# A change to a kernel

A Trainium2 kernel in raw Bass. Each change is traced through the code before it is run; then its result is given, and at the end why.

## The inputs

From the reference program:

~~~python
kernel_name = 'mk_conv_preact_d2_conv_nhwc384_r2_5b3025'
~~~

The reference program's inputs, by name, type and shape:

~~~text
x: float32 [16, 56, 56, 192]
L0_conv_A: float32 [192, 192]
L0_conv_Bm: float32 [192, 192]
L0_conv_Cm: float32 [192, 192]
L0_conv_ln1_w: float32 [192]
L0_conv_ln1_b: float32 [192]
L0_conv_ln2_w: float32 [192]
L0_conv_ln2_b: float32 [192]
L0_conv_W1: float32 [192, 768]
L0_conv_b1: float32 [768]
L0_conv_W2: float32 [768, 192]
L0_conv_b2: float32 [192]
L1_conv_qkv_w: float32 [576, 192]
L1_conv_qkv_b: float32 [576]
L1_conv_proj_w: float32 [192, 192]
L1_conv_proj_b: float32 [192]
L1_conv_rpb_table: float32 [169, 12]
~~~

## The kernel

This version passes the check below. Parts that the changes do not touch are left out, as marked.

~~~python
from contextlib import ExitStack
import numpy as np
import concourse.bass as bass
from concourse import mybir
fp32 = mybir.dt.float32
f32r = mybir.dt.float32r
ALU = mybir.AluOpType
ACT = mybir.ActivationFunctionType
AX = mybir.AxisListType
IMGS, SIDE, C = 16, 56, 192
WS = 7
CELLS = SIDE // WS
WINS = CELLS * CELLS
T = WS * WS
# ... lines 15 to 17 left out
HEADS, HD = 12, 16
P = 128
CB = C - P
JP = HEADS // 2
NT = IMGS // 2
TPC = 4
CHUNKS = NT // TPC
NTOK = TPC * P
FT = HID // P
# ... lines 27 to 30 left out
UP = CELLS // 2
# ... lines 32 to 34 left out
def upto(engine, semaphore, count):
    if isinstance(count, int) and count <= 0:
        return
    engine.wait_ge(semaphore, count)
def build(nc, x, A, Bm, Cm, ln1, ln2, W1, b1, W2, b2,
          qkvT, qkv_b, projT, proj_b, rpb, image_mean, identity, onehot, shift_mask, out):
    top = ExitStack()
    def sem(name):
        return top.enter_context(nc.semaphore(name))
    with top:
        x1_cells = nc.dram_tensor("x1_cells", [CROW, IMGS, CROW, T, C], fp32).ap()
        gn2_rows = nc.dram_tensor("gn2_rows", [IMGS, 2, C], fp32).ap()
        TH = P // GROUPS
        def keep(name, shape):
            return top.enter_context(nc.sbuf_tensor(name, shape, fp32))
        ident = keep("ident", [P, P])
        img_mean = keep("img_mean", [P, 2])
        neg_half = keep("neg_half", [P, TPC])
# ... lines 53 to 61 stand in the diff
                return (a_hi, da), (a_hi, dl), (a_lo, da), (b_hi, db), (b_lo, db)
        with ExitStack() as ctx:
            def sb(name, shape, dt=fp32, where=ctx):
                return where.enter_context(nc.sbuf_tensor(name, shape, dt))
            def ps(name, shape, where=ctx):
# ... lines 67 to 73 stand in the diff
            b1f = sb("b1f", [P, FT])
            hbias = sb("hbias", [P, 2])
            s_w = sem("weights_loaded")
            WEIGHT_LOADS = 11
            with ExitStack() as pre:
                XS = 3
                xs = [sb(f"xs{b}", [P, T, C], where=pre) for b in range(XS)]
# ... lines 81 to 92 left out
                ps_g, ps_h = ps("ps_g0", [P, 512], where=pre), ps("ps_h0", [P, 512], where=pre)
# ... lines 94 to 101 left out
                block = pre.enter_context(nc.Block())
                @block.sync
                def _(sp):
# ... lines 105 to 109 left out
                def _(act):
                    for dst, src in ((ident[:, :], identity), (img_mean[:, :], image_mean),
                                     (raw_2[:, :, :], W2.rearrange("(f p) n -> p f n", p=P)),
                                     (b2b[:, :], b2.partition_broadcast(P)),
                                     (l1[:, :, :], ln1), (l2[:, :, :], ln2), (b1c[:, :], b1)):
                        act.dma_start(dst, src).then_inc(s_w, 16)
                    for raw, src in ((raw_B, Bm), (raw_A, A), (raw_C, Cm), (raw_1, W1)):
                        act.dma_start(raw[:, :, :], src.rearrange("(k p) n -> p k n", p=P)).then_inc(s_w, 16)
# ... lines 118 to 124 stand in the diff
                    pool.memset(acc_x[:, :, :], 0.0)
                    pool.memset(acc_x2[:, :, :], 0.0)
                    pool.memset(neg_half[:, :], -0.5).then_inc(s_i0, 1)
                    pool.wait_ge(s_i0, 1)
# ... lines 129 to 136 stand in the diff
                                       neg_half[:, :].rearrange("p (a b) -> p a b", a=2), ALU.pow).then_inc(s_pow, 1)
                @block.vector
                def _(dve):
                    fold = [0]
                    def link(ins):
                        fold[0] += 1
                        ins.then_inc(s_fold, 1)
                        dve.wait_ge(s_fold, fold[0])
                    for k in range(NT):
                        if k == NT // 2:
                            dve.wait_ge(s_w, 16 * WEIGHT_LOADS)
                            for t in range(2):
                                dve.tensor_scalar(fold_B[:, t, :], raw_B[:, t, :], l1[:, t, 0:1], None, ALU.mult)
                                last = dve.tensor_scalar(fold_1[:, t, :], raw_1[:, t, :], l2[:, t, 0:1], None,
                                                         ALU.mult)
# ... lines 152 to 158 left out
                    link(dve.tensor_tensor(pm[:, 0, :], st[:, :, 1], st[:, :, 4], ALU.add))
                    link(dve.tensor_tensor(sq[:, 0, :], st[:, :, 1], st[:, :, 1], ALU.mult))
                    link(dve.tensor_tensor(sq[:, 1, :], st[:, :, 4], st[:, :, 4], ALU.mult))
                    link(dve.tensor_tensor(sq[:, 0, :], sq[:, 0, :], sq[:, 1, :], ALU.add))
                    link(dve.tensor_tensor(sq[:, 1, :], st[:, :, 2], st[:, :, 5], ALU.add))
                    link(dve.scalar_tensor_tensor(out=pm[:, 1, :], in0=sq[:, 1, :], scalar=1.0 / per,
                                                  in1=sq[:, 0, :], op0=ALU.mult, op1=ALU.add))
                    dve.wait_ge(s_sum, 1)
                    dve.tensor_copy(hbias[:, 0:1], ps_g[:, 0:1])
                    dve.tensor_copy(hbias[0:CB, 1:2], ps_g[0:CB, 1:2])
                    link(dve.tensor_tensor(b1f[:, :], ps_g[:, 8:8 + FT], b1c[:, :], ALU.add))
                    dve.wait_ge(s_sum, 2)
                    sums = ps_h[:, 0:8].rearrange("p (a h q) -> p a h q", a=2, h=2)
                    link(dve.tensor_scalar(gmean[:, :, :], sums[:, 0], 0.5, None, ALU.mult))
                    link(dve.tensor_tensor(gtab[:, 1, :, :], gmean[:, :, :], gmean[:, :, :], ALU.mult))
                    dve.scalar_tensor_tensor(out=gvar[:, :, :], in0=sums[:, 1], scalar=0.5,
                                             in1=gtab[:, 1, :, :], op0=ALU.mult, op1=ALU.subtract).then_inc(s_tab, 1)
                    dve.wait_ge(s_tab, 1)
                    link(dve.tensor_scalar(gvar[:, :, :], gvar[:, :, :], GN_EPS, None, ALU.add))
                    dve.wait_ge(s_pow, 1)
                    link(dve.tensor_tensor(gtab[:, 1, :, :], gmean[:, :, :], gtab[:, 0, :, :], ALU.mult))
# ... lines 180 to 182 left out
                    for a, tab in enumerate((R1, M1)):
                        last = dve.tensor_copy(tab[:, :, :].rearrange("p k (g e) -> p (k g) e", e=CG),
                                               ps_g[:, 256 * a:256 * (a + 1)].unsqueeze(2)
# ... lines 186 to 188 left out
                def _(pe):
                    pe.wait_ge(s_w, 16 * WEIGHT_LOADS)
                    rows = (P, CB)
                    for m in range(2):
                        for t in range(2):
                            pe.matmul(ps_g[0:rows[m], m:m + 1], raw_B[0:rows[t], t, P * m:P * m + rows[m]],
                                      l1[0:rows[t], t, 1:2], start=(t == 0), stop=(t == 1))
                    for f in range(FT):
                        for t in range(2):
                            last = pe.matmul(ps_g[:, 8 + f:9 + f], raw_1[0:rows[t], t, P * f:P * (f + 1)],
                                             l2[0:rows[t], t, 1:2], start=(t == 0), stop=(t == 1))
                    last.then_inc(s_sum, 1)
                    pe.wait_ge(s_fold, 7)
                    for a in range(2):
                        for h in range(2):
                            last = pe.matmul(ps_h[:, 4 * a + 2 * h:4 * a + 2 * h + 2],
# ... lines 205 to 207 left out
                    for a in range(2):
                        for h in range(2):
                            last = pe.matmul(ps_g[:, 256 * a + P * h:256 * a + P * (h + 1)],
                                             gwide[:, 4 * a + 2 * h:4 * a + 2 * h + 2, :].rearrange("p q w -> p (q w)"),
                                             ident[:, :], start=True, stop=True)
                    last.then_inc(s_sum, 1)
            xt = [sb(f"xt{b}", [P, TPC, C]) for b in range(2)]
            res = [sb(f"res{b}", [P, TPC, C]) for b in range(2)]
            xn = [sb(f"xn{b}", [P, TPC, C]) for b in range(2)]
            x1 = [sb(f"x1{b}", [P, TPC, C]) for b in range(2)]
            xn_hi = [sb(f"xn_hi{b}", [P, 2, NTOK], f32r) for b in range(2)]
# ... lines 219 to 224 stand in the diff
            g_hi, g_lo = (sb(name, [P, FT, NTOK], f32r) for name in ("g_hi", "g_lo"))
            LO_DVE, LO_POOL = (0, 1, 4, 5), (2, 3)
            x1sq = sb("x1sq", [P, TPC, C])
            s6a, s6b = sb("s6a", [P, TPC, 6]), sb("s6b", [P, TPC, 6])
# ... lines 229 to 234 stand in the diff
            ps_o = ps("ps_o", [P, 2, 512])
            def tok(t):
                return t[:, :, 0:2 * C]
            def tok_tile(t, k):
                return t[:, k // 2, (k % 2) * C:(k % 2 + 1) * C]
            def two(t):
                return t[:, :, :].rearrange("p (a b) c -> p a (b c)", b=2)
            s_init = sem("init_done")
# ... lines 243 to 254 stand in the diff
            s_w2a, s_w2 = sem("mlp_first_half_summed"), sem("mlp_summed")
            s_xa, s_x1a, s_xb, s_x1 = (sem("x1_first_half_upper"), sem("x1_first_half_ready"),
                                       sem("x1_second_half_upper"), sem("x1_ready"))
            s_sq, s_acc1, s_acc2 = sem("x1_squared"), sem("x1_accumulated"), sem("x1_squares_accumulated")
            s_st = [sem(f"x1_stored{b}") for b in range(2)]
            STORES = 16 * 2 * (TPC + 3)
# ... lines 261 to 268 left out
            def there(n):
                return not isinstance(n, int) or 0 <= n < STEPS
            block = ctx.enter_context(nc.Block())
            @block.sync
            def _(sp):
                def slot(t, c):
                    n = CHUNKS * t + c
                    if there(n + 2):
                        upto(sp, s_res, n + 1)
                        sp.dma_start(xt[c][:, :, :],
                                     x[TPC * c:TPC * (c + 1), :, bass.ds(t + 1, 1), :]
                                     .rearrange("k p t c -> p k (t c)")).then_inc(s_x[c], 16)
                    if there(n - 1):
# ... lines 282 to 285 left out
                        sp.wait_ge(s_x1, n)
                        for q in range(2):
                            imgs = slice(2 * TPC * d + q, 2 * TPC * (d + 1), 2)
                            base = q * WINS
                            rows, cols = bass.ds(1 - a, CELLS), bass.ds(1 - b, CELLS)
                            row, col = bass.ds(CELLS + 1 - a, 1), bass.ds(CELLS + 1 - b, 1)
                            parts = [(x1[d][base:base + WINS, k, :],
                                      x1_cells[rows, imgs.start + 2 * k, cols, bass.ds(u, 1), :]
                                      .rearrange("r w t c -> r w (t c)")) for k in range(TPC)]
                            parts += [(x1[d][base:base + CELLS, :, :],
                                       x1_cells[row, imgs, cols, bass.ds(u, 1), :]
                                       .rearrange("r k w t c -> (r w) k (t c)")),
                                      (x1[d][base:base + WINS:CELLS, :, :],
                                       x1_cells[rows, imgs, col, bass.ds(u, 1), :]
# ... lines 300 to 303 left out
                            for src, dst in parts:
                                sp.dma_start(dst, src).then_inc(s_st[d], 16)
# ... lines 306 to 309 left out
            def _(act):
                act.wait_ge(s_init, 1)
                def upper_parts(hi, full):
                    act.activation(hi[:, 0, :], full[:, 0, :], ACT.Copy)
                    return act.activation(hi[0:CB, 1, :], full[0:CB, 1, :], ACT.Copy)
                def slot(t, c):
                    n = CHUNKS * t + c
                    if there(n + 1):
# ... lines 318 to 330 stand in the diff
                            if f == 0:
                                upto(act, s_w2, n)
                            elif f >= 4:
                                act.wait_ge(s_gld, len(LO_DVE) * n + LO_DVE.index(f - 4) + 1)
                            act.activation(gF[f % 4][:, :], ps_g[:, f % 2, :], ACT.Gelu,
                                           bias=b1f[:, f:f + 1]).then_inc(s_gelu, 1)
                            for g in range(max(f - 1, 0), f + (f == FT - 1)):
                                act.wait_ge(s_gelu, FT * n + g + 1)
                                act.activation(g_hi[:, g, :], gF[g % 4][:, :], ACT.Copy).then_inc(s_gh, 1)
                    if there(n + 2):
# ... lines 341 to 346 stand in the diff
                for c in range(2):
                    pool.memset(h_hi[c][:, :, :].bitcast(fp32), 0.0)
                    last = pool.memset(h_lo[c][:, :].bitcast(fp32), 0.0)
# ... lines 350 to 355 stand in the diff
                        upto(pool, s_x1, n)
# ... lines 357 to 365 stand in the diff
                            pool.tensor_tensor(g_lo[:, f, :], gF[f % 4][:, :], g_hi[:, f, :], ALU.subtract)\
                                .then_inc(s_glp, 1)
# ... lines 368 to 373 stand in the diff
                        upto(pool, s_acc2, n - 1)
                        upto(pool, s_acc1, n - 1)
                        pool.tensor_tensor(x1sq[:, :, :], x1[d][:, :, :], x1[d][:, :, :], ALU.mult).then_inc(s_sq, 1)
                        a = acc_x[:, TPC * d:TPC * (d + 1), :]
                        pool.tensor_tensor(a, a, x1[d][:, :, :], ALU.add).then_inc(s_acc1, 1)
                        pool.wait_ge(s_sq, n)
                        a = acc_x2[:, TPC * d:TPC * (d + 1), :]
                        pool.tensor_tensor(a, a, x1sq[:, :, :], ALU.add).then_inc(s_acc2, 1)
# ... lines 382 to 395 stand in the diff
                    dve.tensor_tensor(x1[b][:, tiles, :], ps_o[:, :, 0:C], res[b][:, tiles, :],
                                      ALU.add).then_inc(partial, 1)
                    dve.wait_ge(partial, count)
                    return dve.tensor_tensor(x1[b][:, tiles, :], ps_o[:, :, C:2 * C], x1[b][:, tiles, :], ALU.add)
                def slot(t, c):
                    n = CHUNKS * t + c
                    if there(n + 2):
                        dve.wait_ge(s_x[c], 16 * (t + 2))
                        upto(dve, s_t1, n + 1)
                        r = slice(TPC * c, TPC * (c + 1))
                        dve.tensor_tensor(xn[c][:, :, :], xt[c][:, :, :], R1[:, r, :], ALU.mult).then_inc(s_gs, 1)
# ... lines 407 to 421 stand in the diff
                            last = dve.bn_stats(s6a[:, k, :], xn[c][:, k, :])
                        last.then_inc(s_st1, 1)
                        dve.wait_ge(s_w, 16 * WEIGHT_LOADS)
                        dve.wait_ge(s_st1, n + 3)
                        for k in range(TPC):
# ... lines 427 to 444 stand in the diff
                            dve.tensor_tensor(g_lo[:, f, :], gF[f % 4][:, :], g_hi[:, f, :], ALU.subtract)\
                                .then_inc(s_gld, 1)
                    if there(n + 1):
                        d = 1 - c
                        dve.wait_ge(s_cm, n + 2)
                        for k in range(TPC):
                            last = dve.bn_stats(s6b[:, k, :], tok_tile(ps_r, k))
                        last.then_inc(s_st2, 1)
                        dve.wait_ge(s_w, 16 * WEIGHT_LOADS)
                        dve.wait_ge(s_st2, n + 2)
                        for k in range(TPC):
# ... lines 456 to 461 stand in the diff
                        lower_parts(xn_hi[c], xn_lo[c], ps_h).then_inc(s_xl, 1)
                    if there(n + 1):
# ... lines 464 to 475 stand in the diff
                            dve.wait_ge(s_acc2, n - 1)
                            dve.wait_ge(s_st[c], STORES * t)
                        x1_half(c, 0, s_xa, n + 1).then_inc(s_x1a, 1)
                slots(dve, slot)
            @block.tensor
            def _(pe):
                pe.wait_ge(s_init, 1)
                def transposes(dst, src):
                    for k in range(TPC):
                        pe.transpose(dst[:, 0, P * k:P * (k + 1)], src[:, k, 0:P], ident[:, :])
                    for k in range(TPC):
                        last = pe.transpose(dst[0:CB, 1, P * k:P * (k + 1)], src[:, k, P:C], ident[:, :])
                    return last
                def second_layer(half):
                    for k in (2 * half, 2 * half + 1):
                        for f in range(FT):
                            both = (ps_o[:, k % 2, 0:2 * C], g_hi, w2[:, f, :, :].rearrange("p a c -> p (a c)"))
                            upper = (ps_o[:, k % 2, 0:C], g_lo, w2[:, f, 0, :])
                            terms = (upper, both) if f == FT - 1 else (both, upper)
                            for i, (dst, g, w) in enumerate(terms):
                                last = pe.matmul(dst, g[:, f, P * k:P * (k + 1)], w,
                                                 start=(f == 0 and i == 0), stop=(f == FT - 1 and i == 1))
                    return last
                def slot(t, c):
                    n = CHUNKS * t + c
                    if there(n + 1):
# ... lines 502 to 512 stand in the diff
                        upto(pe, s_gelu, FT * n)
                        transposes(ps_g, yb).then_inc(s_t2, 1)
                    if there(n - 1):
                        pe.wait_ge(s_x1a, n)
                        second_layer(1).then_inc(s_w2, 1)
                    if there(n):
                        pe.wait_ge(s_yl, n + 1)
                        for f in range(FT):
                            if f >= 2:
                                pe.wait_ge(s_gelu, FT * n + f - 1)
                            terms = W_1.terms(y_hi, y_lo, slice(P * f, P * (f + 1)))
                            for k, (w, v) in enumerate(terms):
                                last = pe.matmul(ps_g[:, f % 2, :], w, v, start=(k == 0), stop=(k == len(terms) - 1))
                            last.then_inc(s_w1, 1)
                    if there(n + 1):
                        d = 1 - c
                        pe.wait_ge(s_hl, n + 2)
                        upto(pe, s_y, n + 1)
                        upto(pe, s_rsum, n + 1)
                        for k in range(TPC):
                            terms = W_C.terms(h_hi[d], h_lo[d], slice(0, C), lambda v: v[:, P * k:P * (k + 1)])
                            for i, (w, v) in enumerate(terms):
                                last = pe.matmul(tok_tile(ps_r, k), v, w, start=(i == 0), stop=(i == len(terms) - 1))
                        last.then_inc(s_cm, 1)
                    if there(n + 2):
                        pe.wait_ge(s_xn, n + 3)
                        upto(pe, s_hl, n + 2)
                        transposes(ps_h, xn[c]).then_inc(s_t1, 1)
                    if there(n):
                        upto(pe, s_x1, n)
# ... lines 543 to 546 left out
        bias_tab = [[top.enter_context(nc.sbuf_tensor(f"bias_{r}{k}", [P, HEADS, T], fp32)) for k in range(2)]
                    for r in range(2)]
        with ExitStack() as ctx:
            def sb(name, shape, dt=fp32):
                return ctx.enter_context(nc.sbuf_tensor(name, shape, dt))
            def ps(name, shape):
                return ctx.enter_context(nc.psum_tensor(name, shape, fp32))
# ... lines 554 to 563 left out
            MB = 512 // HEADS
# ... lines 565 to 567 left out
            NW = 2 * UP
            T2 = 2 * T
            UW = UP * T2
            PA = P // (2 * HD)
            JB = JP // 2
            HB = HEADS // 3
            QB = 256
            W_QKV = Split(ctx, "wqkv", 3 * C)
# ... lines 576 to 581 left out
            xn = sb("xn_u", [P, UP, C])
# ... lines 583 to 615 left out
            s_xb = [sem(f"unit_loaded{b}") for b in range(2)]
# ... lines 617 to 634 left out
            block = ctx.enter_context(nc.Block())
# ... lines 636 to 654 left out
            def _(sp):
                for dst, src in ((hot0[:, :, :], onehot[0:P]), (hot1[:, :, :], onehot[P:RPB]),
                                 (tab0[:, :], rpb[0:P]), (tab1[:, :], rpb[P:RPB]), (mask[:, :, :], shift_mask)):
                    sp.dma_start(dst, src).then_inc(s_l, 16)
                for dst, src in ((raw[:, :, :], qkvT.rearrange("(k p) n -> p k n", p=P)),
                                 (wp[:, 0, :], projT[0:P]), (wp[0:CB, 1, :], projT[P:C]),
                                 (bqkv[:, :], qkv_b),
                                 (pbb[:, :], proj_b.partition_broadcast(P))):
                    sp.dma_start(dst, src).then_inc(s_w3, 16)
# ... lines 664 to 672 left out
                def load(i, c):
                    u = 2 * i + c
                    src = x1_rows[bass.ds(u + IMGS, 1), 1:1 + NW, :, :].rearrange("u (p w) t c -> (u w t) p c", w=2)
                    sp.dma_start(xb[c][0:T2, :, :], src).then_inc(s_xb[c], 16)
                    sp.dma_start(gnr[c][:, :], gn2_rows[bass.ds(u % IMGS, 1), :, :]
                                 .rearrange("u a c -> (u a c)").partition_broadcast(P))\
                      .then_inc(s_xb[c], 16)
                def slot(i, c, r):
                    u = 2 * i + c
                    if is_unit(u + 2):
                        upto(sp, s_rs, u + 1)
                        upto(sp, s_nx, u + 1)
                        load(i + 1, c)
                    if is_unit(u + 1):
                        d = 1 - c
                        sp.wait_ge(s_qkm, 3 * (u + 1) + 2)
                        for b in (1, 0, 2):
# ... lines 690 to 692 left out
                            for e in range(HB):
                                rows = slice(row + HD * e, row + HD * (e + 1))
                                sp.dma_start(Kp[d][rows, k, e, :, :], K[rows, k, :, :]).then_inc(s_kp[d], 16)
# ... lines 696 to 711 left out
            def _(pool):
                pool.wait_ge(s_v2, 5)
                pool.tensor_tensor(tab2[:, 0, :, :], var2[:, :, :],
                                   neg_half[:, :].rearrange("p (a b) -> p a b", a=2), ALU.pow).then_inc(s_p2, 1)
# ... lines 716 to 723 left out
                for t in range(2):
                    last = pool.tensor_tensor(W_QKV.parts[2 * t + 1][:, :], raw[:, t, :], W_QKV.parts[2 * t][:, :],
                                              ALU.subtract)
                last.then_inc(s_pad, 1)
                def norm(u, p):
# ... lines 729 to 731 left out
                    pool.tensor_tensor(e, e, ri[p][:, :].unsqueeze(2).to_broadcast([P, HEADS, T]), ALU.mult)\
                        .then_inc(s_nm, 1)
                def slot(i, c, r):
                    u = 2 * i + c
                    for p in range(UP):
# ... lines 737 to 739 left out
                        if is_unit(u) and p == 0:
                            pool.wait_ge(s_xb[c], 16 * LOADS * (i + 1))
                            upto(pool, s_yo, 2 * (u - 1))
                            pool.tensor_tensor(rs[c][0:T2, :, :], xb[c][0:T2, :, :],
                                               pbb[0:T2, :].unsqueeze(1).to_broadcast([T2, UP, C]), ALU.add)\
                                .then_inc(s_rs, 1)
                        if is_unit(u + 2) and p >= 2:
                            if p == 2:
                                pool.wait_ge(s_xb[c], 16 * LOADS * (i + 2))
                                upto(pool, s_tx, 2 * (u + 2))
                                pool.tensor_tensor(xn[0:T2, :, :], xb[c][0:T2, :, :],
                                                   gnr[c][0:T2, 0:C].unsqueeze(1).to_broadcast([T2, UP, C]), ALU.mult)\
                                    .then_inc(s_ns, 1)
                            else:
                                pool.wait_ge(s_ns, u + 3)
                                pool.tensor_tensor(xn[0:T2, :, :], xn[0:T2, :, :],
                                                   gnr[c][0:T2, C:2 * C].unsqueeze(1).to_broadcast([T2, UP, C]), ALU.subtract)\
# ... lines 757 to 759 left out
            def _(act):
                act.wait_ge(s_w3, 16 * WEIGHT_LOADS3)
                for t in range(2):
                    last = act.activation(W_QKV.parts[2 * t][:, :], raw[:, t, :], ACT.Copy)
# ... lines 764 to 766 left out
                def upper(i, c, h):
                    v, rows = 2 * i + c + 1, slice(0, CB if h else P)
                    act.wait_ge(s_tx, 2 * v + h + 1)
                    if h == 0:
                        upto(act, s_v, 2 * v)
                    act.activation(x_hi[rows, h, :], ps_w(TURN + h)[rows, 0:UW], ACT.Copy).then_inc(s_xh, 1)
                def masked(i, c, m):
                    v, d = 2 * i + c + 1, 1 - c
                    full = ps_w(QK + m)[:, 0:UW].rearrange("p (w t) -> p w t", t=T)
                    act.wait_ge(s_qk, 3 * v + m + 1)
                    if m == 0:
                        upto(act, s_sc, UP * (v - 1))
                        last = act.activation(Q[d][:, 0, :, 0:T], full, ACT.Identity, bias=bqkv[:, 0:1])
                    else:
                        rows, k = (CB, 1) if m == 1 else (P, 0)
                        if m == 1 and (not isinstance(v, int) or v >= 1):
                            act.wait_ge(s_kp[1 - d], 16 * K_SPREADS * (i + 1))
                        last = act.activation(K[0:rows, k, :, :], full[0:rows], ACT.Identity,
                                              bias=bqkv[0:rows, 3 - m:4 - m])
                    last.then_inc(s_qkm, 1)
                def slot(i, c, r):
                    u = 2 * i + c
                    nxt = is_unit(u + 1)
                    for p in range(UP):
                        pu, pp = (u, p - 1) if p else (u - 1, UP - 1)
                        if is_unit(pu):
                            k = UP * u + p - 1
                            act.wait_ge(s_sub, k + 1)
                            upto(act, s_pt, k - 3)
# ... lines 796 to 800 left out
                        if is_unit(lu):
                            act.wait_ge(s_pt, k + 1)
                            upto(act, s_pv, k - 1)
                            act.activation(PT[lp % 2][0:T2, :, :].rearrange("p (a b) (w t) -> p a (b w) t", a=2, w=2),
                                           ps_t[0:T2, :, 0:JB * P].rearrange("p a (n t) -> p a n t", t=SLOT)[:, :, :, 0:T],
                                           ACT.Copy).then_inc(s_ptc, 1)
# ... lines 807 to 810 left out
                        if nxt and p == 3:
                            act.wait_ge(s_v, 2 * (u + 1) + 2)
                            copied(act, i, c)
                            act.activation(V[0:T2, 2:4, :], v_sum(1), ACT.Copy).then_inc(s_vc[1], 1)
                        if nxt and p == 0:
                            upper(i, c, 0)
                        if is_unit(lu):
                            act.wait_ge(s_pv, k + 1)
                            upto(act, s_pj, 2 * (lu - 1))
                            for h, rows in enumerate((P, CB)):
                                last = act.activation(oT[lc][lp][0:rows, h, :], ps_v[0:rows, h * T2:(h + 1) * T2],
                                                      ACT.Identity, bias=bqkv[0:rows, 3 + h:4 + h])
                            last.then_inc(s_o, 1)
                        if nxt and p == 0:
                            upper(i, c, 1)
                units(act, slot)
            @block.vector
            def _(dve):
# ... lines 829 to 833 left out
                for k, acc in enumerate((acc_x, acc_x2)):
                    last = dve.tensor_reduce(pm2[:, k, :], acc[:, :, :].rearrange("p k (g e) -> p (k g) e", e=CG),
                                             AX.X, ALU.add)
# ... lines 837 to 840 left out
                link(dve.tensor_scalar(mean2[:, :, :], sums[:, 0], per, None, ALU.mult))
                link(dve.tensor_tensor(tab2[:, 1, :, :], mean2[:, :, :], mean2[:, :, :], ALU.mult))
                link(dve.scalar_tensor_tensor(out=var2[:, :, :], in0=sums[:, 1], scalar=per,
                                              in1=tab2[:, 1, :, :], op0=ALU.mult, op1=ALU.subtract))
                link(dve.tensor_scalar(var2[:, :, :], var2[:, :, :], GN_EPS, None, ALU.add))
                dve.wait_ge(s_p2, 1)
                link(dve.tensor_tensor(tab2[:, 1, :, :], mean2[:, :, :], tab2[:, 0, :, :], ALU.mult))
# ... lines 848 to 852 left out
                dve.memset(wp[CB:P, 1, :], 0.0)
# ... lines 854 to 863 left out
                for r in range(2):
                    for k in range(2):
                        last = dve.tensor_tensor(bias_tab[r][k][:, :, :], base[:, :, :],
                                                 mask[:, 2 * r + k, :].unsqueeze(1).to_broadcast([P, HEADS, T]), ALU.add)
# ... lines 868 to 870 left out
                def lower(i, c, h):
                    v, rows = 2 * i + c + 1, slice(0, CB if h else P)
                    dve.wait_ge(s_xh, 2 * v + h + 1)
                    dst = x_lo[:, :] if h == 0 else x_hi[CB:P, 1, :]
                    dve.tensor_tensor(dst, ps_w(TURN + h)[rows, 0:UW], x_hi[rows, h, :],
                                      ALU.subtract).then_inc(s_xl, 1)
                def queries_b(i, c):
                    v = 2 * i + c + 1
                    full = ps_w(QK + 1)[:, 0:UW].rearrange("p (w t) -> p w t", t=T)
                    dve.wait_ge(s_qk, 3 * v + 2)
                    upto(dve, s_sc, UP * (v - 1))
                    dve.tensor_scalar(Q[1 - c][0:CB, 1, :, 0:T], full[CB:P], bqkv[CB:P, 1:2], None,
                                      ALU.add).then_inc(s_qb, 1)
                def finish(i, c, half):
# ... lines 885 to 890 left out
                    full = ps_w(OUT1 if half else OUT0)[0:T2, 0:2 * C].rearrange("p (a c) -> p a c", a=2)
                    dve.tensor_tensor(yo[d][0:T2, ab, :], full, rs[d][0:T2, ab, :], ALU.add).then_inc(s_yo, 1)
                def slot(i, c, r):
                    u = 2 * i + c
                    nxt = is_unit(u + 1)
                    for p in range(UP):
                        k = UP * u + p
                        pu, pp = (u, p - 1) if p else (u - 1, UP - 1)
                        if is_unit(u):
                            dve.wait_ge(s_sc, k + 1)
                            tab = bias_tab[r][p // (UP - 1)][:, :, :].rearrange("p (a h) m -> p a (h m)", a=3)
                            dve.scalar_tensor_tensor(out=L[p][:, :, :].rearrange("p (a h) m -> p a (h m)", a=3),
                                                     in0=s_block(slice(0, 3)), scalar=HD ** -0.5,
                                                     in1=tab, op0=ALU.mult, op1=ALU.add).then_inc(s_lg, 1)
                            dve.wait_ge(s_lg, k + 1)
                            dve.tensor_reduce(mx[p][:, :], L[p][:, :, :], AX.X, ALU.max).then_inc(s_mx, 1)
                        if is_unit(pu):
                            dve.wait_ge(s_ex, k)
                            dve.tensor_reduce(sm[pp][:, :], E[pp][:, :, :], AX.X, ALU.add).then_inc(s_sm, 1)
                            dve.wait_ge(s_sm, k)
                            dve.reciprocal(ri[pp][:, :], sm[pp][:, :]).then_inc(s_ri, 1)
                        if is_unit(u):
                            dve.wait_ge(s_mx, k + 1)
                            dve.tensor_tensor(L[p][:, :, :], L[p][:, :, :],
                                              mx[p][:, :].unsqueeze(2).to_broadcast([P, HEADS, T]),
                                              ALU.subtract).then_inc(s_sub, 1)
# ... lines 917 to 931 left out
            def _(pe):
# ... lines 933 to 939 left out
                for m in range(T):
                    dst = ps_b[0:T, m // MB, (m % MB) * HEADS:(m % MB + 1) * HEADS]
# ... lines 942 to 948 left out
                def turn(i, c, h):
# ... lines 950 to 956 left out
                    rows = CB if h else P
# ... lines 958 to 961 left out
                def project(i, c, m):
# ... lines 963 to 966 left out
                    terms = W_QKV.terms(x_hi, x_lo, slice(P * m, P * (m + 1)))
# ... lines 968 to 970 left out
                def values(i, c, half):
# ... lines 972 to 975 left out
                    for a in range(2):
                        p = 2 * half + a
                        terms = W_QKV.terms(x_hi, x_lo, slice(2 * C, 3 * C), lambda t: t[:, T2 * p:T2 * (p + 1)])
# ... lines 979 to 998 left out
                def slot(i, c, r):
# ... lines 1000 to 1002 left out
                    for p in range(UP):
                        lu, lc, lp = lagged(u, c, p)
                        if is_unit(u):
# ... lines 1006 to 1008 left out
                            for w, b in ((0, 0), (0, 2), (1, 0), (1, 2), (0, 1), (1, 1)):
                                row, chunk = key_block(b)
                                rows = slice(row, row + HB * HD)
# ... lines 1012 to 1100 left out
def kernel(**inputs):
# ... lines 1102 to 1114 left out
    first, second = np.r_[0:CB, P:C], np.r_[CB:P]
# ... lines 1116 to 1130 left out
~~~

## The check

Each version is built for the chip and then run in the instruction-level simulator with its race detector on. The run must end, and the outputs must be finite and agree with the reference within bounds. A version can fail by a data race, a semaphore race, a deadlock, NaN or inf, wrong values, a read of memory that it has not written, or a refusal by the build. The simulator fills memory that was never written with NaN and refuses most reads of bytes that still belong to an earlier tile.

## Change 1, to the kernel above

~~~diff
--- before.py
+++ after.py
@@ -53,9 +53,20 @@
         acc_x = keep("acc_x", [P, NT, C])
         acc_x2 = keep("acc_x2", [P, NT, C])
         class Split:
-            def __init__(self, ctx, name, cols):
-                self.parts = [ctx.enter_context(nc.sbuf_tensor(f"{name}_{k}", [P, cols], f32r))
+            def __init__(self, ctx, name, cols, beside=0):
+                self.cols, self.beside = cols, beside
+                self.parts = [ctx.enter_context(nc.sbuf_tensor(f"{name}_{k}", [P, cols + beside * (k[-1] == "i")], f32r))
                               for k in ("a_hi", "a_lo", "b_hi", "b_lo")]
+            def upper(self, t):
+                return self.parts[2 * t][:, 0:self.cols]
+            def lower(self, t):
+                return self.parts[2 * t + 1][:, :]
+            def lower_beside(self, t):
+                return self.parts[2 * t][:, self.cols:self.cols + self.beside]
+            def packed_terms(self, data_hi, data_lo):
+                both = slice(self.cols - self.beside, self.cols + self.beside)
+                a_hi, _, b_hi, _ = self.parts
+                return ((a_hi[:, both], data_hi[:, 0, :]), (a_hi[:, both], data_lo[:, :]), (b_hi[:, both], data_hi[:, 1, :]))
             def terms(self, data_hi, data_lo, cols, pick=lambda t: t):
                 a_hi, a_lo, b_hi, b_lo = (w[:, cols] for w in self.parts)
                 da, db, dl = pick(data_hi[:, 0, :]), pick(data_hi[:, 1, :]), pick(data_lo[:, :])
@@ -67,7 +78,8 @@
                 return where.enter_context(nc.psum_tensor(name, shape, fp32))
             R1 = sb("R1", [P, NT, C])
             M1 = sb("M1", [P, NT, C])
-            W_B, W_A, W_C = (Split(ctx, name, C) for name in ("wB", "wA", "wC"))
+            W_B, W_A = (Split(ctx, name, C, CB) for name in ("wB", "wA"))
+            W_C = Split(ctx, "wC", C)
             W_1 = Split(ctx, "w1", HID)
             w2 = sb("w2", [P, FT, 2, C], f32r)
             b2b = sb("b2b", [P, C])
@@ -118,7 +130,7 @@
                     act.wait_ge(s_fold, 1)
                     for full, parts in ((fold_B, W_B), (raw_A, W_A), (raw_C, W_C), (fold_1, W_1)):
                         for t in range(2):
-                            act.activation(parts.parts[2 * t][:, :], full[:, t, :], ACT.Copy)
+                            act.activation(parts.upper(t), full[:, t, :], ACT.Copy)
                     act.activation(w2[:, :, 0, :], raw_2[:, :, :], ACT.Copy).then_inc(s_wh, 1)
                 @block.gpsimd
                 def _(pool):
@@ -129,8 +141,10 @@
                     pool.wait_ge(s_wh, 1)
                     for full, parts in ((fold_B, W_B), (raw_A, W_A), (raw_C, W_C), (fold_1, W_1)):
                         for t in range(2):
-                            pool.tensor_tensor(parts.parts[2 * t + 1][:, :], full[:, t, :],
-                                               parts.parts[2 * t][:, :], ALU.subtract)
+                            pool.tensor_tensor(parts.lower(t), full[:, t, :], parts.upper(t), ALU.subtract)
+                            if parts.beside:
+                                pool.tensor_tensor(parts.lower_beside(t), full[:, t, P:C], parts.upper(t)[:, P:C],
+                                                   ALU.subtract)
                     pool.tensor_tensor(w2[:, :, 1, :], raw_2[:, :, :], w2[:, :, 0, :], ALU.subtract)
                     pool.wait_ge(s_fold, 11)
                     pool.tensor_tensor(gtab[:, 0, :, :], gvar[:, :, :],
@@ -219,6 +233,7 @@
             xn_lo = [sb(f"xn_lo{b}", [P, NTOK], f32r) for b in range(2)]
             h_hi = [sb(f"h_hi{b}", [P, 2, NTOK], f32r) for b in range(2)]
             h_lo = [sb(f"h_lo{b}", [P, NTOK], f32r) for b in range(2)]
+            h_low, h_b = sb("h_low", [P, NTOK]), sb("h_b", [P, NTOK])
             yb = sb("yb", [P, TPC, C])
             y_hi, y_lo = sb("y_hi", [P, 2, NTOK], f32r), sb("y_lo", [P, NTOK], f32r)
             gF = [sb(f"gF{b}", [P, NTOK]) for b in range(4)]
@@ -229,6 +244,8 @@
             mva, mvb = sb("mva", [P, TPC, 2]), sb("mvb", [P, TPC, 2])
             vea, veb = sb("vea", [P, TPC]), sb("veb", [P, TPC])
             rsa, rsb = sb("rsa", [P, TPC]), sb("rsb", [P, TPC])
+            nma, nmb = sb("nma", [P, TPC]), sb("nmb", [P, TPC])
+            ofa, ofb = sb("ofa", [P, TPC]), sb("ofb", [P, TPC])
             ps_h = ps("ps_h", [P, 2, 512])
             ps_g = ps("ps_g", [P, 2, 512])
             ps_r = ps("ps_r", [P, 2, 512])
@@ -243,12 +260,12 @@
             s_x = [sem(f"x_loaded{b}") for b in range(2)]
             s_gs, s_gn = sem("gn_scaled"), sem("gn_done")
             s_st1, s_ag1, s_ve1 = sem("ln1_stats"), sem("ln1_aggregated"), sem("ln1_var_eps")
-            s_rs1, s_xn = sem("ln1_rstd"), sem("xn_ready")
+            s_rs1, s_of1, s_xn = sem("ln1_rstd"), sem("ln1_offset"), sem("xn_ready")
             s_t1, s_xh, s_xl = sem("xn_transposed"), sem("xn_hi_ready"), sem("xn_lo_ready")
-            s_scan, s_hh, s_hl = sem("scan_summed"), sem("h_hi_ready"), sem("h_lo_ready")
+            s_scan, s_hc, s_hb, s_hh, s_hl = sem("scan_summed"), sem("h_b_low_copied"), sem("h_b_summed"), sem("h_hi_ready"), sem("h_lo_ready")
             s_cm, s_res, s_rsum = sem("mixed"), sem("residual_ready"), sem("residual_summed")
             s_st2, s_ag2, s_ve2 = sem("ln2_stats"), sem("ln2_aggregated"), sem("ln2_var_eps")
-            s_rs2, s_y = sem("ln2_rstd"), sem("y_ready")
+            s_rs2, s_of2, s_y = sem("ln2_rstd"), sem("ln2_offset"), sem("y_ready")
             s_t2, s_yh, s_yl = sem("y_transposed"), sem("y_hi_ready"), sem("y_lo_ready")
             s_w1, s_gelu = sem("hidden_summed"), sem("hidden_ready")
             s_gh, s_gld, s_glp = sem("hidden_hi_ready"), sem("hidden_lo_ready_dve"), sem("hidden_lo_ready_pool")
@@ -318,13 +335,20 @@
                         d = 1 - c
                         act.wait_ge(s_scan, n + 2)
                         upto(act, s_cm, n)
-                        for k, rows in enumerate((P, CB)):
-                            last = act.activation(h_hi[d][0:rows, k, :], ps_h[0:rows, k, :], ACT.Identity,
-                                                  bias=hbias[0:rows, k:k + 1])
-                        last.then_inc(s_hh, 1)
+                        act.activation(h_low[0:CB, :], ps_h[CB:P, 1, :], ACT.Copy).then_inc(s_hc, 1)
+                        act.activation(h_hi[d][:, 0, :], ps_h[:, 0, :], ACT.Identity, bias=hbias[:, 0:1])
                     if there(n):
                         act.wait_ge(s_t2, n + 1)
                         upper_parts(y_hi, ps_g).then_inc(s_yh, 1)
+                    if there(n + 2):
+                        act.wait_ge(s_of1, n + 3)
+                        for k in range(TPC):
+                            last = act.activation(xn[c][:, k, :], xn[c][:, k, :], ACT.Identity,
+                                                  bias=ofa[:, k:k + 1], scale=rsa[:, k:k + 1])
+                        last.then_inc(s_xn, 1)
+                    if there(n + 1):
+                        act.wait_ge(s_hb, n + 2)
+                        act.activation(h_hi[d][0:CB, 1, :], h_b[0:CB, :], ACT.Copy).then_inc(s_hh, 1)
                     if there(n):
                         for f in range(FT):
                             act.wait_ge(s_w1, FT * n + f + 1)
@@ -341,6 +365,14 @@
                         act.wait_ge(s_t1, n + 3)
                         upto(act, s_scan, n + 1)
                         upper_parts(xn_hi[c], ps_h).then_inc(s_xh, 1)
+                    if there(n + 1):
+                        act.wait_ge(s_of2, n + 2)
+                        act.wait_ge(s_rsum, n + 2)
+                        upto(act, s_t2, n + 1)
+                        for k in range(TPC):
+                            last = act.activation(yb[:, k, :], tok_tile(ps_r, k), ACT.Identity,
+                                                  bias=ofb[:, k:k + 1], scale=rsb[:, k:k + 1])
+                        last.then_inc(s_y, 1)
                 slots(act, slot)
             @block.gpsimd
             def _(pool):
@@ -350,6 +382,11 @@
                 last.then_inc(s_init, 1)
                 def slot(t, c):
                     n = CHUNKS * t + c
+                    if there(n + 2):
+                        pool.wait_ge(s_ve1, n + 3)
+                        pool.tensor_tensor(rsa[:, :], vea[:, :], neg_half[:, :], ALU.pow).then_inc(s_rs1, 1)
+                        pool.wait_ge(s_rs1, n + 3)
+                        pool.tensor_tensor(ofa[:, :], nma[:, :], rsa[:, :], ALU.mult).then_inc(s_of1, 1)
                     if there(n + 1):
                         d = 1 - c
                         pool.wait_ge(s_gs, n + 2)
@@ -357,9 +394,6 @@
                         pool.tensor_tensor(res[d][:, :, :], xt[d][:, :, :],
                                            b2b[:, :].unsqueeze(1).to_broadcast([P, TPC, C]),
                                            ALU.add).then_inc(s_res, 1)
-                    if there(n + 2):
-                        pool.wait_ge(s_ve1, n + 3)
-                        pool.tensor_tensor(rsa[:, :], vea[:, :], neg_half[:, :], ALU.pow).then_inc(s_rs1, 1)
                     if there(n):
                         for f in LO_POOL:
                             pool.wait_ge(s_gh, FT * n + f + 1)
@@ -368,6 +402,8 @@
                     if there(n + 1):
                         pool.wait_ge(s_ve2, n + 2)
                         pool.tensor_tensor(rsb[:, :], veb[:, :], neg_half[:, :], ALU.pow).then_inc(s_rs2, 1)
+                        pool.wait_ge(s_rs2, n + 2)
+                        pool.tensor_tensor(ofb[:, :], nmb[:, :], rsb[:, :], ALU.mult).then_inc(s_of2, 1)
                     if there(n - 1):
                         d = 1 - c
                         pool.wait_ge(s_x1, n)
@@ -382,14 +418,9 @@
                 slots(pool, slot)
             @block.vector
             def _(dve):
-                def lower_parts(hi, lo, full, bias=None):
+                def lower_parts(hi, lo, full):
                     for k, rows, dst in ((0, P, lo[:, :]), (1, CB, hi[CB:P, 1, :])):
-                        src, up = full[0:rows, k, :], hi[0:rows, k, :]
-                        if bias is None:
-                            last = dve.tensor_tensor(dst, src, up, ALU.subtract)
-                        else:
-                            last = dve.scalar_tensor_tensor(out=dst, in0=src, scalar=bias[0:rows, k:k + 1], in1=up,
-                                                            op0=ALU.add, op1=ALU.subtract)
+                        last = dve.tensor_tensor(dst, full[0:rows, k, :], hi[0:rows, k, :], ALU.subtract)
                     return last
                 def x1_half(b, half, partial, count):
                     tiles = slice(2 * half, 2 * half + 2)
@@ -407,15 +438,6 @@
                         dve.wait_ge(s_gs, n + 3)
                         dve.tensor_tensor(xn[c][:, :, :], xn[c][:, :, :], M1[:, r, :],
                                           ALU.subtract).then_inc(s_gn, 1)
-                    if there(n + 1):
-                        dve.wait_ge(s_hh, n + 2)
-                        lower_parts(h_hi[1 - c], h_lo[1 - c], ps_h, hbias).then_inc(s_hl, 1)
-                    if there(n):
-                        dve.wait_ge(s_yh, n + 1)
-                        lower_parts(y_hi, y_lo, ps_g).then_inc(s_yl, 1)
-                    if there(n - 1):
-                        dve.wait_ge(s_w2, n)
-                        x1_half(1 - c, 1, s_xb, n).then_inc(s_x1, 1)
                     if there(n + 2):
                         dve.wait_ge(s_gn, n + 3)
                         for k in range(TPC):
@@ -427,18 +449,29 @@
                             last = dve.bn_aggr(mva[:, k, :], s6a[:, k, :])
                         last.then_inc(s_ag1, 1)
                         dve.wait_ge(s_ag1, n + 3)
+                        dve.tensor_scalar(nma[:, :], mva[:, :, 0], -1.0, None, ALU.mult)
                         dve.tensor_scalar(vea[:, :], mva[:, :, 1], LN_EPS, None, ALU.add).then_inc(s_ve1, 1)
+                    if there(n):
+                        dve.wait_ge(s_yh, n + 1)
+                        lower_parts(y_hi, y_lo, ps_g).then_inc(s_yl, 1)
+                    if there(n + 1):
+                        d = 1 - c
+                        dve.wait_ge(s_hc, n + 2)
+                        dve.scalar_tensor_tensor(out=h_b[0:CB, :], in0=ps_h[0:CB, 1, :], scalar=hbias[0:CB, 1:2],
+                                                 in1=h_low[0:CB, :], op0=ALU.add, op1=ALU.add).then_inc(s_hb, 1)
+                        dve.wait_ge(s_hh, n + 2)
+                        dve.scalar_tensor_tensor(out=h_lo[d][:, :], in0=ps_h[:, 0, :], scalar=hbias[:, 0:1],
+                                                 in1=h_hi[d][:, 0, :], op0=ALU.add, op1=ALU.subtract)
+                        dve.tensor_tensor(h_hi[d][CB:P, 1, :], h_b[0:CB, :], h_hi[d][0:CB, 1, :],
+                                          ALU.subtract).then_inc(s_hl, 1)
+                    if there(n - 1):
+                        dve.wait_ge(s_w2, n)
+                        x1_half(1 - c, 1, s_xb, n).then_inc(s_x1, 1)
                     if there(n):
                         for f in LO_DVE[:2]:
                             dve.wait_ge(s_gh, FT * n + f + 1)
                             dve.tensor_tensor(g_lo[:, f, :], gF[f % 4][:, :], g_hi[:, f, :], ALU.subtract)\
                                 .then_inc(s_gld, 1)
-                    if there(n + 2):
-                        dve.wait_ge(s_rs1, n + 3)
-                        for k in range(TPC):
-                            last = dve.tensor_scalar(xn[c][:, k, :], xn[c][:, k, :], mva[:, k, 0:1], rsa[:, k:k + 1],
-                                                     ALU.subtract, ALU.mult)
-                        last.then_inc(s_xn, 1)
                     if there(n):
                         for f in LO_DVE[2:]:
                             dve.wait_ge(s_gh, FT * n + f + 1)
@@ -456,6 +489,7 @@
                             last = dve.bn_aggr(mvb[:, k, :], s6b[:, k, :])
                         last.then_inc(s_ag2, 1)
                         dve.wait_ge(s_ag2, n + 2)
+                        dve.tensor_scalar(nmb[:, :], mvb[:, :, 0], -1.0, None, ALU.mult)
                         dve.tensor_scalar(veb[:, :], mvb[:, :, 1], LN_EPS, None, ALU.add).then_inc(s_ve2, 1)
                     if there(n + 2):
                         dve.wait_ge(s_xh, n + 3)
@@ -464,12 +498,6 @@
                         d = 1 - c
                         dve.wait_ge(s_res, n + 2)
                         dve.tensor_tensor(two(res[d]), tok(ps_r), two(res[d]), ALU.add).then_inc(s_rsum, 1)
-                        dve.wait_ge(s_rs2, n + 2)
-                        upto(dve, s_t2, n + 1)
-                        for k in range(TPC):
-                            last = dve.tensor_scalar(yb[:, k, :], tok_tile(ps_r, k), mvb[:, k, 0:1], rsb[:, k:k + 1],
-                                                     ALU.subtract, ALU.mult)
-                        last.then_inc(s_y, 1)
                     if there(n):
                         dve.wait_ge(s_w2a, n + 1)
                         if not isinstance(n, int) or n >= 2:
@@ -502,11 +530,13 @@
                         d = 1 - c
                         pe.wait_ge(s_xl, n + 2)
                         upto(pe, s_hl, n)
-                        for m, rows in enumerate((P, CB)):
-                            cols = slice(P * m, P * m + rows)
-                            terms = (*W_B.terms(xn_hi[d], xn_lo[d], cols), *W_A.terms(h_hi[d], h_lo[d], cols))
+                        first = slice(0, P)
+                        for m, terms in enumerate(((*W_B.terms(xn_hi[d], xn_lo[d], first),
+                                                    *W_A.terms(h_hi[d], h_lo[d], first)),
+                                                   (*W_B.packed_terms(xn_hi[d], xn_lo[d]),
+                                                    *W_A.packed_terms(h_hi[d], h_lo[d])))):
                             for k, (w, v) in enumerate(terms):
-                                last = pe.matmul(ps_h[0:rows, m, :], w, v, start=(k == 0), stop=(k == len(terms) - 1))
+                                last = pe.matmul(ps_h[:, m, :], w, v, start=(k == 0), stop=(k == len(terms) - 1))
                         last.then_inc(s_scan, 1)
                     if there(n):
                         pe.wait_ge(s_y, n + 1)
~~~

### Trace

1. The hunks in order.
 - `Split` gains `beside`, `upper`, `lower`, `lower_beside` and `packed_terms`; the hi parts widen from 192 to 256 columns for `W_B` and `W_A`.
 - The ACT and Pool preamble write through these, and Pool adds `lower_beside`.
 - New SBUF: `h_low`, `h_b`, `nma`, `nmb`, `ofa`, `ofb`. New semaphores: `s_of1`, `s_of2`, `s_hc`, `s_hb`.
 - ACT: h copy split in two, `xn` and `yb` normalisation added. Pool: `ofa`/`ofb` products, LN1 block moved first.
 - DVE: blocks reordered, normalisations removed, negated means added. PE: second scan half packed into 128 rows of `ps_h` bank 1.

2. Weight layout. `beside * (k[-1] == "i")` gives 64 extra columns to a_hi and b_hi only. `upper` is 0:192, `lower_beside` 192:256, and `both = slice(128, 256)`: columns 128:192 carry hi weights of outputs 128..191, columns 192:256 their low parts. Is any byte of 192:256 unwritten? Pool runs `full[:, t, P:C]` minus `upper(t)[:, P:C]` for t = 0 and 1, all 128 partitions, after `s_wh`. `W_C` and `W_1` have beside 0. All are written.

3. The algebra. The old half-1 terms were a_hi·da, a_hi·dl, a_lo·da, b_hi·db, b_lo·db. The packed version gives rows 0:64 = hi·da + hi·dl + hi·db and rows 64:128 = lo·da + lo·dl + lo·db. Their sum equals the old result plus a tiny lo·dl. `h_b` adds rows 0:64, the bias and `h_low` (rows 64:128 copied). No term is lost.

4. PSUM. Six matmuls write `ps_h[:, 1, :]`, 128 rows by 512 fp32, one 2 KiB bank, start on the first only; the half-0 chain is in bank 0. The Trainium skill's PSUM page says `first_mm` clears a bank over written quadrants, and no other group is open in bank 1. The xn transposes still write and are read back only in rows 0:CB there.

5. Do ACT and DVE meet in one bank of `ps_h`? ACT reads bank 1 for `h_low` and increments `s_hc`, then reads bank 0 for `h_hi[d][:, 0, :]`. DVE waits `s_hc` before bank 1, and waits `s_hh` before bank 0. ACT's `s_hh` sits on a later instruction of its strict FIFO, so the bank 0 read is over. PE's transposes into `ps_h` wait `upto(pe, s_hl, n + 2)`, after DVE's last read. Closed.

6. Data hazards on the temporaries.
 - `h_b`: DVE writes (`s_hb`), ACT waits it and increments `s_hh`, DVE waits `s_hh` before reading `h_b`; its own write is thereby ordered too.
 - `h_low`: ACT overwrites it next slot; ACT already waited `s_hb` of this slot, so DVE's read is done.
 - `h_hi[d]`: PE reads old h in the scan before `s_scan` = n+2, and the mix read is under `upto(act, s_cm, n)`. ACT waits both.

7. LN1 on ACT, at n = 0 (chunk 2). DVE makes `nma` after `s_ag1` >= 3, then `vea` with `s_ve1` = 3 behind it. Pool waits 3, makes `rsa`, waits `s_rs1` >= 3, makes `ofa`, `s_of1` = 3. ACT waits 3 and writes `xn[c]` in place as in·rstd − mean·rstd; PE waits `s_xn` 3. Could DVE at n = 1 overwrite `nma` or `vea` under Pool? DVE in slot 0 waits `s_hh` 2, incremented by ACT after its xn block, hence after `s_of1` 3. The same chain protects `rsa` and `ofa`, since Pool's next write waits `s_ve1` 4. In slot -2 no h block runs; there DVE waits `s_xh` 1, which follows `s_t1`, `s_xn`, `s_of1`.

8. LN2. DVE writes `nmb`, `veb` (`s_ve2` n+2), Pool `rsb` and `ofb`, ACT waits `s_of2` and `s_rsum` n+2 before `tok_tile(ps_r, k)`. Both DVE readers of `ps_r`, the statistics and the residual sum, precede `s_rsum`, so no bank clash there. PE refills `ps_r` only after `upto(pe, s_y, n + 1)`; next slot that is `s_y` n+2, so `nmb`, `rsb`, `ofb` are free when DVE passes the next `s_cm`. `yb` is guarded by `s_t2` n+1.

9. Does the reordered wait graph close? Middle trip, n = 5.
 - PE scan needs `s_xl` 7, made in slot 4; ACT then copies h; PE's y transposes need `s_y` 6, the end of ACT slot 4.
 - DVE first does xn and `s_ve1` 8, needing `s_t1` 6 (slot 3) and a load. The load needs `s_res` 6, Pool slot 4, which precedes Pool's wait for `s_ve1` 8.
 - Pool gives `s_of1` 8. ACT: y upper, `s_yh` 6, xn, then waits `s_hb` 7.
 - DVE: y lower after `s_yh` 6, `h_b` after `s_hc` 7, then `s_hh` 7 from ACT. That exchange has no cycle: `s_hb` precedes ACT's wait and `s_hh` follows it.
 - DVE waits `s_w2` 5; PE's second half needs only `s_x1a` 5 from slot 4. Hidden layers run after `s_yl` 6, with ACT's `s_gld` waits met by DVE's first two g_lo operations.
 - PE mixes after `s_hl` 7, transposes xn after `s_xn` 8. DVE LN2 stats, `s_xl` 8, `s_rsum` 7; ACT's xn upper and yb follow.

10. Ends. Slot -2 runs only n+2 blocks; slot -1 adds n+1 blocks with `s_hh` 1, and ACT's two h blocks share the condition, so `d` is set. At n = STEPS-1 the n+1 and n+2 blocks vanish together on all engines; at n = STEPS only the n-1 blocks stay. Each altered semaphore has one incrementing engine: `s_xn` and `s_y` moved wholly to ACT.

11. Legality. DVE's two SBUF inputs `h_b[0:CB]` and `h_hi[0:CB]` both start at partition 0, and the pointer scalar also. `h_b`'s operation has one PSUM input. Pool's new operands are SBUF only. ACT takes [P,1] bias and scale pointers, as the Trainium skill's ScalarE page allows, and moves partitions 64:128 to 0:64 as whole quadrants.

12. Space. The main phase grows by 1024 + 4096 + 64 bytes; its printed buffers come to about 155 KB. The preamble grows only 1024 bytes next to three 37632-byte `xs` tiles; its total depends on omitted lines and cannot be formed.

13. Weighing. No fault was found. The riskiest access is DVE's read of `ps_h` bank 1 beside ACT's reads, closed by `dve.wait_ge(s_hc, n + 2)`, then `dve.wait_ge(s_hh, n + 2)` for bank 0. The forecast is a pass, with the unprinted preamble space as residual doubt.

Verdict before the run: it passes the check (chance of passing: 88 in 100).

### Result

The version passed the check. It also gave the right result on a Trainium2 chip.

## Why change 1 passed

A near version failed with a data race:

~~~text
PsumBankConflict: PSUM bank conflict (core 0): Activation READ(ps_r) and the earlier DVE READ(ps_r) both use PSUM bank 4, partitions 0-31, and nothing orders them: the earlier instruction is DVE instruction #319 and engine Activation is only synchronized with DVE instructions through #316.
Prior Instruction I-1590 : DVE TensorTensor wait:S[residual_ready]>=1 out=[dt.float32@res0_set:[[768, 128], [1, 768]]] in=[dt.float32@ps_r_set:[[1024, 128], [512, 2], [1, 384]], dt.float32@res0_set:[[768, 128], [1, 768]]] op=AluOpType.add  update:S[residual_summed]++1
[cut]
~~~

From that version to this one:

~~~diff
--- before.py
+++ after.py
@@ -368,4 +368,5 @@
                     if there(n + 1):
                         act.wait_ge(s_of2, n + 2)
+                        act.wait_ge(s_rsum, n + 2)
                         upto(act, s_t2, n + 1)
                         for k in range(TPC):
@@ -382,4 +383,9 @@
                 def slot(t, c):
                     n = CHUNKS * t + c
+                    if there(n + 2):
+                        pool.wait_ge(s_ve1, n + 3)
+                        pool.tensor_tensor(rsa[:, :], vea[:, :], neg_half[:, :], ALU.pow).then_inc(s_rs1, 1)
+                        pool.wait_ge(s_rs1, n + 3)
+                        pool.tensor_tensor(ofa[:, :], nma[:, :], rsa[:, :], ALU.mult).then_inc(s_of1, 1)
                     if there(n + 1):
                         d = 1 - c
@@ -389,9 +395,4 @@
                                            b2b[:, :].unsqueeze(1).to_broadcast([P, TPC, C]),
                                            ALU.add).then_inc(s_res, 1)
-                    if there(n + 2):
-                        pool.wait_ge(s_ve1, n + 3)
-                        pool.tensor_tensor(rsa[:, :], vea[:, :], neg_half[:, :], ALU.pow).then_inc(s_rs1, 1)
-                        pool.wait_ge(s_rs1, n + 3)
-                        pool.tensor_tensor(ofa[:, :], nma[:, :], rsa[:, :], ALU.mult).then_inc(s_of1, 1)
                     if there(n):
                         for f in LO_POOL:
~~~

The easiest break was moving the `yb` normalisation from DVE to ACT. Previously DVE both summed the residual from `ps_r` and normalised `tok_tile(ps_r, k)`, in its own order. Now ACT reads `ps_r`, and `act.wait_ge(s_of2, n + 2)` reaches back only through Pool to `veb` and `s_ve2`. After that, DVE still issues the two subtractions of `lower_parts(xn_hi[c], xn_lo[c], ps_h)` and then the residual sum, which reads `ps_r` again.

The near version lacked `act.wait_ge(s_rsum, n + 2)`. Its message names exactly this pair: an Activation READ of `ps_r` and DVE #319, a TensorTensor whose update is `residual_summed`, in bank 4. Activation was synchronized only through #316, likely the `veb` instruction, since two subtractions fit between it and #319.

In the passing version `s_rsum` is incremented by that sum. As both DVE readers of `ps_r` precede it, ACT cannot start early. The Pool lines that also differ do not order this pair, since none of them waits on `s_rsum`. By the printed code they remove a second fault that the message does not report, a circular wait from slot 1 on: Pool's `res` block waits `s_x1` n, DVE reaches that only after `s_hh` n+2, ACT gives that only after `s_of1` n+3, and the near version's Pool made `s_of1` after `res`. The message states the rule: two engines using one PSUM bank and the same partitions must be ordered, reads included. The PSUM skill page agrees, reporting ScalarE-read with VectorE-read collisions on trn2. The near version on a chip: not run.

The trace in hindsight. The forecast was right. Step 8 decided it: it names `s_of2` and `s_rsum`, and notes that both DVE readers of `ps_r`, the statistics and the residual sum, precede `s_rsum`. That is the order missing from the near version. Two side remarks are false, without effect on the verdict. Step 10 has the n+1 and n+2 blocks vanish together at n = STEPS-1, but `there(n + 2)` is already false at n = STEPS-2, where the n+1 blocks still run. The end of step 9 lets ACT's xn upper follow `s_xl` 8, but DVE waits `s_xh` 8 from that very block before `s_xl` 8; only yb follows `s_rsum` 7. Step 13 ranked the `ps_h` exchange as riskiest; the near run shows the `ps_r` pair also depends on one added wait. Step 12 left the preamble total open because lines are omitted; the build of the passing version settles that it fits.

To carry over. When a PSUM read moves to another engine, check that the new reader is ordered, one way or the other, with each remaining read of that bank and the same partitions by the old engine, not only with the values it computes with; reads against reads count.
